# A change to a kernel

A Trainium2 kernel in raw Bass for eight cores. Each change is traced through the code before it is run; then its result is given, and at the end why.

## The inputs

From the reference program:

~~~python
kernel_name = 'mk_seq_postln_d1_jaxref_2048_6a10a5'
~~~

The reference program's inputs, by name, type and shape, before any split over the cores:

~~~text
L0_attn_x: float32 [8, 2048, 2048]
L0_attn_nu_log: float32 [256]
L0_attn_theta_log: float32 [256]
L0_attn_B_re: float32 [256, 2048]
L0_attn_B_im: float32 [256, 2048]
L0_attn_C_re: float32 [2048, 256]
L0_attn_C_im: float32 [2048, 256]
L0_attn_D: float32 [2048]
L0_ffn_norm_w: float32 [2048]
L0_ffn_w_gv: float32 [16384, 2048]
L0_ffn_w_out: float32 [2048, 8192]
~~~

## The kernel

This version passes the check below. Parts that the changes do not touch are left out, as marked.

~~~python
import numpy as np
import ml_dtypes
import concourse.bass as bass
import concourse.mybir as mybir
from concourse.bass_utils import run_bass_kernel_spmd
F32 = mybir.dt.float32
BF16 = mybir.dt.bfloat16
F16 = mybir.dt.float16
F8 = mybir.dt.float8e4
I32 = mybir.dt.int32
AF = mybir.ActivationFunctionType
OP = mybir.AluOpType
AX = mybir.AxisListType
D = 2048
T = 2048
NS = 256
OH = 8192
UN = OH // 128
NC = 4
EPS = 1e-5
QB = 127.0
TWO_PI = 6.283185307179586
RND = 1536.0
OPS = {1: 0, 2: 1, 3: 2, 7: 3, 5: 4, 6: 5, 4: 6}
SEMS = ("vec", "act", "pe", "pool", "d_const", "d_rep", "d_iota", "d_b0", "d_b1", "d_c",
# ... lines 26 to 29 left out
class Count:
    def __init__(self, known):
        self.known, self.at, self.n, self.sem = known, {}, {}, {}
    def did(self, sem, *event):
        self.n[sem] = self.n.get(sem, 0) + 1
        if event:
            self.at[event] = (sem, self.n[sem])
        return self.sem[sem], 1
    def landed(self, sem, *event):
        self.n[sem] = self.n.get(sem, 0) + 16
        if event:
            self.at[event] = (sem, self.n[sem])
        return self.sem[sem], 16
    def when(self, *event):
        sem, value = ("vec", 1) if self.known is None else self.known[event]
        return self.sem[sem], value
    def own(self, sem):
        return self.sem[sem], self.n[sem]
def build_program(known=None):
    nc = bass.Bass("TRN2", target_bir_lowering=False)
    C = Count(known)
    did, landed, when, own = C.did, C.landed, C.when, C.own
    x_h = nc.dram_tensor("x", [T, D], F32, kind="ExternalInput").ap()
    B_h = nc.dram_tensor("B", [128, 16, 512], F32, kind="ExternalInput").ap()
    C_h = nc.dram_tensor("C", [128, 4, D], F32, kind="ExternalInput").ap()
    nul_h = nc.dram_tensor("nul", [128, 2], F32, kind="ExternalInput").ap()
    thl_h = nc.dram_tensor("thl", [128, 2], F32, kind="ExternalInput").ap()
    Dv_h = nc.dram_tensor("Dv", [128, D], F32, kind="ExternalInput").ap()
    nw_h = nc.dram_tensor("nw", [128, D], F32, kind="ExternalInput").ap()
    wg_h = nc.dram_tensor("wg", [4 * UN, 128, 1024], F32, kind="ExternalInput").ap()
    wo_h = nc.dram_tensor("wo", [128, 128, 1024], F32, kind="ExternalInput").ap()
# ... lines 61 to 64 left out
    iota_h = nc.inline_tensor(np.tile(np.arange(1, 513, dtype=np.float32), (128, 1)), "iota").ap()
    x1sp = nc.dram_tensor("x1sp", [16, 128, D], F32, kind="Internal").ap()
    h2sp = nc.dram_tensor("h2sp", [NC, 128, UN, 512], BF16, kind="Internal").ap()
    wca = nc.dram_tensor("wca", [4, 2, 128, 8, 2, 768], F8, kind="Internal").ap()
    wcb = nc.dram_tensor("wcb", [4, 2, 128, 8, 2, 1024], F8, kind="Internal").ap()
    out_h = nc.dram_tensor("out", [T, D], F32, kind="ExternalOutput").ap()
    h2st = h2sp.rearrange("(u h) p j t -> h p u j t", h=2)
    WORDS = 53184
    arena = nc.alloc_sbuf_tensor("arena", [128, WORDS], F32)
    ps = nc.alloc_psum_tensor("ps", [128, 4096], F32)
    def f32(at, n):
        return arena[:, at:at + n]
    def f16(at, n):
        return arena[:, at:at + n // 2].bitcast(F16)
    def b16(at, n):
        return arena[:, at:at + n // 2].bitcast(BF16)
    def f8(at, n):
        return arena[:, at:at + n // 4].bitcast(F8)
    def bank(k):
        return ps[:, k * 512:(k + 1) * 512]
    def pair(k):
        return ps[:, k * 1024:(k + 1) * 1024]
    KB = 52352
    c_id, c_ones, c_idh, c_idb = f32(KB, 128), f32(KB + 128, 128), f16(KB + 256, 128), b16(KB + 320, 128)
    slots = f32(KB + 384, 256)
    def col(k, n=1):
        return arena[:, KB + 640 + k:KB + 640 + k + n]
    nul, thl, pA, pB, mag, gam = col(0, 2), col(2, 2), col(4, 2), col(6, 2), col(8, 2), col(10, 2)
    th, nth, thw, nthw = col(14), col(15), col(16), col(17)
# ... lines 94 to 107 left out
    def car(nh, im):
        return col(84 + nh * 2 + im)
    xT = b16(16384, 8192).rearrange("p (a t) -> p a t", a=16)
    CB = b16(20480, 8192).rearrange("p (s d) -> p s d", s=4)
    XR = [f32(at, 2048) for at in (24576, 26624, 28672, 30720)]
    cosT = [f32(32768 + nh * 1024, 512) for nh in range(2)]
    sinT = [f32(32768 + nh * 1024 + 512, 512) for nh in range(2)]
    H = b16(34816, 2048).rearrange("p (s t) -> p s t", s=4)
    t1, t2, t3, t4 = (f32(35840 + 512 * k, 512) for k in range(4))
    DR, NW, HN = f32(37888, 2048), f32(39936, 2048), f32(41984, 2048)
    iota = HN[:, 0:512]
    Q16 = f16(44032, 2048)
    AB = [f32(45056 + 1024 * k, 1024) for k in range(7)]
    def op_at(o, u):
        return o * 4096 + u * 2048
    def operand(o, u):
        return f16(op_at(o, u), 4096)
    BB = [b16(op_at(3, 1), 4096).rearrange("p (a n) -> p a n", a=8),
          b16(op_at(2, 1), 4096).rearrange("p (a n) -> p a n", a=8)]
    QUAD = {(0, 0): 0, (0, 1): 3, (1, 0): 1, (1, 1): 2}
# ... lines 128 to 130 left out
    RAW = [f32(33280 + 1024 * k, 1024) for k in range(3)]
    SGN = [f16(36352 + 512 * k, 1024) for k in range(2)]
    dqrep = f32(37376, 2048)
    MX, MN = b16(39424, 2048), b16(40448, 2048)
    BS1 = [f32(41472 + 1024 * k, 1024) for k in range(2)]
    BY, BU, BG = (f32(43520 + 1024 * k, 1024) for k in range(3))
    H2 = b16(46592, 2048)
    WRAW = [f32(47616 + 1024 * k, 1024) for k in range(2)]
    QW = [f16(49664 + 512 * k, 1024) for k in range(2)]
    SGW = f16(50688, 1024)
    CMB = [f8(51200 + 448 * k, 1792) for k in range(2)]
    WA = [f8(7168 * k, 12288).rearrange("p (m c o n) -> p m c o n", m=8, c=2, o=3) for k in range(2)]
    WBB = [f8(7168 * k + 3072, 16384).rearrange("p (m c o n) -> p m c o n", m=8, c=2, o=4) for k in range(2)]
    MOVA, MOVB = {1: 0, 2: 1, 6: 2}, {3: 0, 7: 1, 5: 2, 4: 3}
    def xs(b, o):
        return f16(14336 + 7168 * b + 1024 * o, 2048)
    ACC = f32(28672, 8192).rearrange("p (u h d) -> p u h d", u=2, h=2)
    Z = [f32(36864 + 2048 * k, 2048) for k in range(4)]
    TF = [f32(45056, 2048), f32(43008, 2048)]
    HR = [arena[:, 47616 + 1024 * k:47616 + 1024 * (k + 1)] for k in range(3)]
    S2R = [f32(50688 + 512 * k, 512) for k in range(2)]
    DG = f32(51712, 512)
    XO = {1: 0, 2: 1, 7: 2, 4: 3, 5: 4, 6: 5, 3: 6}
    NABS = 4 * UN
    NWA = 128
    def wpos(j, place):
        if j < 22:
            k = j * 6 + place
            return [("sum", k)] if k < NWA else []
        if 23 <= j < 63:
            lo, hi = (j - 23) * NWA // 40, (j - 22) * NWA // 40
            places = (0, 2, 3, 5) if hi - lo == 4 else (0, 2, 5)
            return [("item", lo + places.index(place))] if place in places else []
        return []
    WORDER = [one for j in range(UN) for place in range(6) for one in wpos(j, place)]
    def sync_program(s):
        s.dma_start(out=nul, in_=nul_h[:]).then_inc(*landed("d_const"))
        s.dma_start(out=thl, in_=thl_h[:]).then_inc(*landed("d_const"))
        s.dma_start(out=c_id, in_=id_h[:]).then_inc(*landed("d_const"))
        s.dma_start(out=c_idh, in_=idh_h[:]).then_inc(*landed("d_const"))
        s.dma_start(out=c_idb, in_=idb_h[:]).then_inc(*landed("d_const"))
        s.dma_start(out=c_ones, in_=ones_h[:]).then_inc(*landed("d_const", "const"))
        s.dma_start(out=iota, in_=iota_h[:]).then_inc(*landed("d_iota", "iota"))
        for i in range(4):
            s.dma_start(out=XR[i], in_=x_h[i * 128:(i + 1) * 128, :]).then_inc(*landed(f"d_xa{i}", "x", 0, i))
        s.dma_start(out=DR, in_=Dv_h[:]).then_inc(*landed("d_rep"))
        s.dma_start(out=NW, in_=nw_h[:]).then_inc(*landed("d_rep", "rep"))
        for n in range(NABS):
            if n >= 7:
                s.wait_ge(*when("abs", n - 7))
            s.dma_start(out=AB[n % 7], in_=wg_h[n]).then_inc(*landed(f"d_abs{n % 7}", "ld", n))
        def wgload(n):
            if n < 4 * UN:
                s.dma_start(out=RAW[n % 3], in_=wg_h[n]).then_inc(
                    *landed(f"d_w{n % 3}", "w", n))
        def woload(i):
            if i < len(WORDER):
                kind, k = WORDER[i]
                if i >= 2:
                    s.wait_ge(*when("wused", *WORDER[i - 2]))
                s.dma_start(out=WRAW[i % 2], in_=wo_h[k]).then_inc(
                    *landed(f"d_wo{i % 2}", "wo", kind, k))
        s.wait_ge(*when("H", 3, 1))
        s.wait_ge(*when("mix", 3, 3))
        for n in range(3):
            wgload(n)
        s.wait_ge(*when("abs", NABS - 1))
        for n in range(2, 8):
            s.wait_ge(*when("abs", NABS - n))
        woload(0)
        woload(1)
        i = 2
        for j in range(-1, UN - 1):
            for qd in range(4):
                for place in ((), (0, 1, 2), (3,), (4,))[qd]:
                    if j >= 0 and wpos(j, place):
                        woload(i)
                        i += 1
                s.wait_ge(*when("sg", 4 * (j + 1) + qd))
                wgload(4 * (j + 1) + qd + 3)
            if j >= 0 and wpos(j, 5):
                woload(i)
                i += 1
        def waload(n):
            s.dma_start(out=WA[n % 2].rearrange("p m c o n -> p m (c o n)"),
                        in_=wca[n % 8 // 2, n % 2].rearrange("p m c n -> p m (c n)")).then_inc(
                *landed(f"d_wa{n % 2}", "wa", n))
        def wbload(n):
            s.dma_start(out=WBB[n % 2].rearrange("p m c o n -> p m (c o n)"),
                        in_=wcb[n % 8 // 2, n % 2].rearrange("p m c n -> p m (c n)")).then_inc(
                *landed(f"d_wb{n % 2}", "wb", n))
        def hrload(i):
            m, g = i // 4, i % 4
            c, kq = m // 4, m % 4
            j0 = (32 if g >= 2 else 0) + kq * 8 + (g % 2) * 4
            s.dma_start(out=HR[i % 3].bitcast(BF16), in_=h2sp[c][:, j0:j0 + 4, :].rearrange("p j t -> p (j t)")
                        ).then_inc(*landed(f"d_hr{i % 3}", "hr", i))
        s.wait_ge(*when("wc", NWA - 1))
        s.wait_ge(*when("wc", NWA - 2))
        s.wait_ge(*when("cmb", NWA - 1))
        s.wait_ge(*when("h2st", UN - 2, 0))
        s.wait_ge(*when("h2st", UN - 2, 1))
        for i in range(3):
            hrload(i)
        s.wait_ge(*when("mm", UN - 1, 2))
        waload(0)
        wbload(0)
        s.wait_ge(*when("mm", UN - 1, 3))
        waload(1)
        wbload(1)
        s.wait_ge(*when("h2st", UN - 1, 0))
        s.wait_ge(*when("h2st", UN - 1, 1))
        for i in range(3, 7):
            s.wait_ge(*when("q2", i - 3))
            hrload(i)
        s.wait_ge(*when("am2t", 1))
        for i in range(4):
            s.dma_start(out=Z[i], in_=x1sp[i]).then_inc(*landed(f"d_z{i}", "z1", 0, i))
        for n in range(32):
            c, kq, du = n // 8, n % 8 // 2, n % 2
            if n >= 1 and n + 1 < 32:
                s.wait_ge(*when("om", n - 1, 4))
                wbload(n + 1)
            if n + 2 < 32:
                s.wait_ge(*when("om", n, 2))
                s.wait_ge(*when("om", n, 6))
                waload(n + 2)
            for i in range(7 + n * 2, 9 + n * 2):
                if i < 64:
                    s.wait_ge(*when("q2", i - 3))
                    hrload(i)
        for i in range(4):
            for half in range(2):
                s.wait_ge(*when("fin" if half == 0 else "finb", 3, i))
                s.dma_start(out=out_h[(12 + i) * 128:(13 + i) * 128, half * 1024:(half + 1) * 1024],
                            in_=Z[i][:, half * 1024:(half + 1) * 1024]).then_inc(*landed("d_oh", "oh"))
        for i in range(4):
            s.wait_ge(*when("out", 2, i))
        s.wait_ge(*when("oh"))
    def pool_program(g):
        for k in range(2):
            g.dma_start(out=BB[k], in_=B_h[:, 8 * k:8 * k + 8, :]).then_inc(*landed(f"d_b{k}", "b", k))
        g.dma_start(out=CB, in_=C_h[:]).then_inc(*landed("d_c", "c"))
        g.wait_ge(*when("rep"))
        g.tensor_scalar(DR, DR, 1.0, None, OP.add).then_inc(*did("pool", "dr"))
        for c in range(NC):
            for i in range(4):
                g.wait_ge(*when("xt", c, i, 3))
                g.wait_ge(*own("pool"))
                g.tensor_tensor(XR[i], XR[i], DR, OP.mult).then_inc(*did("pool", "xd", c, i))
            for i in range(4):
                k = c * 4 + i
                g.wait_ge(*when("x1", c, i))
                g.dma_start(out=x1sp[k], in_=XR[i]).then_inc(*landed(f"d_st{i}", "x1st", c, i))
                if k:
                    g.wait_ge(*when("q", (k - 1) // 4, (k - 1) % 4))
                if k == 0:
                    g.wait_ge(*when("trig", 3))
                g.tensor_tensor(HN, XR[i], NW, OP.mult).then_inc(*did("pool", "hn", c, i))
                if c + 1 < NC and i:
                    g.wait_ge(*when("x1st", c, i - 1))
                    g.wait_ge(*when("hn", c, i - 1))
                    r0 = (c + 1) * 512 + (i - 1) * 128
                    g.dma_start(out=XR[i - 1], in_=x_h[r0:r0 + 128, :]).then_inc(
                        *landed(f"d_xb{i - 1}", "x", c + 1, i - 1))
            if c + 1 < NC:
                g.wait_ge(*when("x1st", c, 3))
                g.wait_ge(*own("pool"))
                r0 = (c + 1) * 512 + 3 * 128
                g.dma_start(out=XR[3], in_=x_h[r0:r0 + 128, :]).then_inc(*landed("d_xb3", "x", c + 1, 3))
        def combine(k):
            q11, q12, q21, q22 = (QW[k % 2][:, 256 * i:256 * (i + 1)] for i in range(4))
            y11, y21, t2_, y22, t3_, t1_, t4_ = (CMB[k % 2][:, 256 * i:256 * (i + 1)] for i in range(7))
            g.wait_ge(*when("wadd", k))
            if k >= 2:
                g.wait_ge(*when("wc", k - 2))
            g.tensor_tensor(t1_, q12, q11, OP.subtract, saturate=False).then_inc(*did("pool"))
            g.tensor_copy(y11, q11, saturate=False).then_inc(*did("pool"))
            g.tensor_tensor(t3_, q22, q12, OP.subtract, saturate=False).then_inc(*did("pool"))
            g.wait_ge(*own("pool"))
            g.tensor_tensor(t2_, q22, t1_, OP.subtract, saturate=False).then_inc(*did("pool"))
            g.tensor_copy(y21, q21, saturate=False).then_inc(*did("pool"))
            g.tensor_copy(y22, q22, saturate=False).then_inc(*did("pool"))
            g.wait_ge(*own("pool"))
            g.tensor_tensor(t4_, q21, t2_, OP.subtract, saturate=False).then_inc(*did("pool", "cmb", k))
            g.wait_ge(*own("pool"))
            mm, du, ch = k // 4, k // 2 % 2, k % 2
            g.dma_start(out=wca[mm // 8, du][:, mm % 8, ch, :], in_=CMB[k % 2][:, 0:768]).then_inc(
                *landed(f"d_wc{k % 2}"))
            g.dma_start(out=wcb[mm // 8, du][:, mm % 8, ch, :], in_=CMB[k % 2][:, 768:1792]).then_inc(
                *landed(f"d_wc{k % 2}", "wc", k))
        def h2store(j, h):
            g.wait_ge(*when("h2", j, h))
            g.dma_start(out=h2st[h][:, :, j, :], in_=H2[:, h * 1024:(h + 1) * 1024].rearrange(
                "p (u t) -> p u t", u=2)).then_inc(*landed(f"d_h2{h}", "h2st", j, h))
        def combine_at(j, place):
            for kind, k in wpos(j, place):
                if kind == "item":
                    combine(k)
        for j in range(UN + 1):
            if j:
                combine_at(j - 1, 5)
                h2store(j - 1, 0)
            if j < UN:
                combine_at(j, 0)
            if j:
                h2store(j - 1, 1)
            if j < UN:
                combine_at(j, 2)
                combine_at(j, 3)
        for c in range(NC - 1):
            for i in range(4):
                g.wait_ge(*when("fin", c, i))
                k = c * 4 + i
                g.dma_start(out=out_h[k * 128:(k + 1) * 128, :], in_=Z[i]).then_inc(
                    *landed(f"d_out{i}", "out", c, i))
            for i in range(4):
                g.wait_ge(*when("out", c, i))
                g.dma_start(out=Z[i], in_=x1sp[c * 4 + 4 + i]).then_inc(*landed(f"d_zb{i}", "z1", c + 1, i))
    def act_program(a):
        abs_at = [0]
        def abs_sum(count):
            for n in range(abs_at[0], min(abs_at[0] + count, NABS)):
                a.wait_ge(*when("ld", n))
                a.activation(AB[n % 7], AB[n % 7], AF.Abs, accum_out=slots[:, n:n + 1]).then_inc(
                    *did("act", "abs", n))
            abs_at[0] = min(abs_at[0] + count, NABS)
        def x_evict(c, i, g):
            a.wait_ge(*when("xt", c, i, g))
            if c and i == 0 and g == 0:
                a.wait_ge(*when("bu", c - 1, 3))
            a.activation(xT[:, 4 * g:4 * g + 4, i * 128:(i + 1) * 128],
                         bank(4 + g % 2).rearrange("p (a t) -> p a t", a=4), AF.Copy).then_inc(
                *did("act", "xe", c, i, g))
        def q_evict(c, i, kh):
            u, h = c // 2, c % 2
            a.wait_ge(*when("qt", c, i, kh))
            if c == 3:
                a.wait_ge(*when("bu", 3, 3))
            a.activation(operand(QUAD[kh, h], u).rearrange("p (a t) -> p a t", a=8)[:, :, i * 128:(i + 1) * 128],
                         bank(6 + kh).bitcast(F16).rearrange("p (a t) -> p a t", a=8), AF.Copy,
                         bias=-RND).then_inc(*did("act", "qe", c, i, kh))
        def root(c, i):
            k = i % 2
            a.wait_ge(*when("var", c, i))
            a.activation(sq[k], sq[k], AF.Sqrt).then_inc(*did("act", "root", c, i))
# ... lines 377 to 433 left out
        def sign(j, qd):
            if j >= UN:
                return
            n = 4 * j + qd
            dst = (SX11, SX12, SX21, SX22[j % 2])[qd]
            a.wait_ge(*when("w", n))
            if n == 0:
                a.wait_ge(*when("th"))
                a.wait_ge(*when("hn", 3, 3))
            if qd == 0 and j:
                a.wait_ge(*when("mm", j - 1, 1))
                a.wait_ge(*when("S3", j - 1))
            elif qd == 1 and j:
                a.wait_ge(*when("mm", j - 1, 2))
                a.wait_ge(*when("S4", j - 1))
            elif qd == 2 and j:
                a.wait_ge(*when("mm", j - 1, 7))
            elif qd == 3 and j >= 2:
                a.wait_ge(*when("mm", j - 2, 4))
            a.activation(dst, RAW[n % 3], AF.Sign, bias=nth).then_inc(*did("act"))
            if n >= 2:
                a.wait_ge(*when("qa", n - 2))
            a.activation(SGN[n % 2], RAW[n % 3], AF.Sign, bias=th).then_inc(*did("act", "sg", n))
        def wplace(j, place):
            for kind, k in wpos(j, place):
                raw = WRAW[WORDER.index((kind, k)) % 2]
                a.wait_ge(*when("wo", kind, k))
                if kind == "sum":
# ... lines 462 to 466 left out
                if k >= 2:
                    a.wait_ge(*when("cmb", k - 2))
                a.activation(QW[k % 2], raw, AF.Sign, bias=nthw).then_inc(*did("act"))
                if k:
# ... lines 471 to 474 left out
        for j in range(UN + 1):
            if j < UN:
                a.wait_ge(*when("mm", j, 1))
                if j >= 2:
                    a.wait_ge(*when("h2", j - 2, 0))
# ... lines 480 to 488 left out
            wplace(j, 0)
            a.wait_ge(*when("mm", j, 6))
            if j:
                a.wait_ge(*when("h2", j - 1, 0))
            a.activation(BY, pair(j % 2), AF.Copy).then_inc(*did("act", "y", j))
            wplace(j, 2)
            sign(j + 1, 1)
            a.wait_ge(*when("g11", j))
            a.activation(BS1[j % 2], BS1[j % 2], AF.Silu).then_inc(*did("act", "silu11", j))
            wplace(j, 3)
            sign(j + 1, 2)
            a.wait_ge(*when("mm", j, 5))
            if j:
                a.wait_ge(*when("h2", j - 1, 1))
            a.activation(BU, pair(j % 2), AF.Copy).then_inc(*did("act", "u", j))
            sign(j + 1, 3)
            wplace(j, 5)
        def s2rep(c):
            a.wait_ge(*when("s2mm", c))
            if c >= 2:
                a.wait_ge(*when("hs", (c - 1) * 16 - 1))
            else:
                a.wait_ge(*when("wc", NWA - 1))
                a.wait_ge(*when("wc", NWA - 2))
            a.activation(S2R[c % 2], bank(0) if c == 0 else bank(4), AF.Copy).then_inc(*did("act", "s2r", c))
        def round2(i):
            a.wait_ge(*when("hs", i))
            a.activation(HR[i % 3].bitcast(F16), TF[i % 2 if i < 4 else 0], AF.Copy, bias=RND).then_inc(*did("act", "rd", i))
        def root2(c, i):
            a.wait_ge(*when("var2", c, i))
            a.activation(sq2[i], sq2[i], AF.Sqrt).then_inc(*did("act", "root2", c, i))
        def final(c, i):
            a.wait_ge(*when("nm", c, i))
            z_ = Z[i] if c < 3 else Z[i][:, 0:1024]
            a.activation(z_, z_, AF.Identity, bias=nm2[i], scale=rc2[i]).then_inc(*did("act", "fin", c, i))
        s2rep(0)
        for i in range(4):
            round2(i)
        for n in range(32):
            m, c = n // 2, n // 8
            if n % 8 == 5 and c + 1 < NC:
                s2rep(c + 1)
            if n % 8 == 5 and c:
                for i in range(4):
                    root2(c - 1, i)
            if m + 1 < 16:
                if n % 2 == 0:
                    for i in range(3):
                        round2(4 * (m + 1) + i)
                else:
                    round2(4 * (m + 1) + 3)
            if n % 8 == 5 and c:
                for i in range(4):
                    final(c - 1, i)
        root2(3, 0)
        for i in range(4):
            if i < 3:
                root2(3, i + 1)
            final(3, i)
    def pe_program(t):
        def x_transpose(c, i):
            t.wait_ge(*when("x", c, i))
            for g in range(4):
                n = (c * 4 + i) * 4 + g
                if n >= 2:
                    t.wait_ge(*when("xe", (n - 2) // 16, (n - 2) // 4 % 4, (n - 2) % 4))
                for k in range(4):
                    at = (4 * g + k) * 128
                    r = t.transpose(bank(4 + g % 2)[:, k * 128:(k + 1) * 128], XR[i][:, at:at + 128], c_id)
                r.then_inc(*did("pe", "xt", c, i, g))
        def q_transpose(c, i):
            t.wait_ge(*when("q", c, i))
            k0 = c * 4 + i
            for kh in range(2):
                if k0:
                    t.wait_ge(*when("qe", (k0 - 1) // 4, (k0 - 1) % 4, kh))
                for k in range(8):
                    at = (8 * kh + k) * 128
                    r = t.transpose(bank(6 + kh).bitcast(F16)[:, k * 128:(k + 1) * 128], Q16[:, at:at + 128], c_idh)
                r.then_inc(*did("pe", "qt", c, i, kh))
        def mix(c, i):
            if i == 0:
                t.wait_ge(*when("H", c, 1))
                if c == 0:
                    t.wait_ge(*when("c"))
            else:
                t.wait_ge(*when("z", c, i - 1))
            for dg in range(4):
                for st in range(4):
                    r = t.matmul(bank(dg), H[:, st, i * 128:(i + 1) * 128], CB[:, st, dg * 512:(dg + 1) * 512],
                                 start=(st == 0), stop=(st == 3))
            r.then_inc(*did("pe", "mix", c, i))
# ... lines 581 to 615 left out
        def lhs(j, p):
            return {1: SX11, 2: SX12, 3: SS4[j % 2], 4: SX22[j % 2], 5: SS1, 6: SS2, 7: SX21}[p]
        def gv(j, p):
            dst = pair({1: j % 2, 3: j % 2, 5: j % 2, 6: j % 2, 2: 2, 4: 3, 7: 3}[p])
            for kt in range(8):
                for u in range(2):
                    r = t.matmul(dst[:, u * 512:(u + 1) * 512], lhs(j, p)[:, kt * 128:(kt + 1) * 128],
                                 operand(OPS[p], u)[:, kt * 512:(kt + 1) * 512],
                                 start=(kt == 0 and p in (1, 2, 7)), stop=(kt == 7), skip_group_check=p in (3, 4, 5, 6))
            r.then_inc(*did("pe", "mm", j, p))
        for c in range(NC):
            t.wait_ge(*when("dqr", c))
# ... lines 628 to 667 left out
        def s2mm(c):
            t.wait_ge(*when("diag2", c))
            if c == 0:
                t.wait_ge(*when("g12", UN - 2))
            t.matmul(bank(0) if c == 0 else bank(4), c_ones, DG, start=True, stop=True).then_inc(
                *did("pe", "s2mm", c))
        def om(n, p):
            dst = pair({1: n % 2, 3: n % 2, 5: n % 2, 6: n % 2, 2: 2, 4: 3, 7: 3}[p])
            x_ = xs(n // 2 % 2, XO[p])
            for mm in range(8):
                w_ = WA[n % 2][:, mm, :, MOVA[p], :] if p in MOVA else WBB[n % 2][:, mm, :, MOVB[p], :]
                for u in range(2):
                    r = t.matmul(dst[:, u * 512:(u + 1) * 512].rearrange("p (c n) -> p c n", c=2),
                                 x_[:, (mm * 2 + u) * 128:(mm * 2 + u + 1) * 128], w_,
                                 start=(mm == 0 and p in (1, 2, 7)), stop=(mm == 7),
                                 skip_group_check=p in (3, 4, 5, 6))
            r.then_inc(*did("pe", "om", n, p))
# ... lines 685 to 691 left out
        for n in range(33):
            m = n // 2
            if n < 32:
                t.wait_ge(*when("wa", n))
                t.wait_ge(*when("q2", 4 * m + 1))
                if n == 0:
                    t.wait_ge(*when("s2r", 0))
# ... lines 699 to 709 left out
            if n == 0:
                t.wait_ge(*when("q2", 3))
                om(n, 2)
            t.wait_ge(*when("C2", m, 2))
            t.wait_ge(*when("a11a", n))
            om(n, 6)
            if n:
                t.wait_ge(*when("a11b", n - 1))
                if n % 8 == 5 and n // 8 + 1 < NC:
                    s2mm(n // 8 + 1)
                    t.wait_ge(*when("s2r", n // 8 + 1))
# ... lines 721 to 730 left out
    def vec_program(v):
        def after():
            v.wait_ge(*own("vec"))
        v.wait_ge(*when("p2"))
        v.tensor_scalar(pB, pB, 1.0, None, OP.add).then_inc(*did("vec", "v1"))
        v.wait_ge(*when("p3"))
        v.tensor_scalar(pA, nul, 0.0, None, OP.max).then_inc(*did("vec"))
        after()
        v.tensor_tensor(pA, pA, pB, OP.add).then_inc(*did("vec", "v3"))
        v.wait_ge(*when("p7"))
        v.tensor_scalar(gam, gam, -1.0, 1.0, OP.mult, OP.add).then_inc(*did("vec"))
        after()
        v.tensor_scalar(gam, gam, 0.0, None, OP.max).then_inc(*did("vec", "v5"))
        v.wait_ge(*when("theta"))
        v.wait_ge(*when("iota"))
        v.tensor_scalar(thl, thl, 1.0 / TWO_PI, None, OP.mult).then_inc(*did("vec"))
# ... lines 747 to 753 left out
            v.tensor_copy(t2.bitcast(I32), t1).then_inc(*did("vec"))
# ... lines 755 to 757 left out
            v.tensor_copy(t3, t2.bitcast(I32)).then_inc(*did("vec"))
            after()
            v.tensor_tensor(t1, t1, t3, OP.subtract).then_inc(*did("vec"))
            after()
            v.scalar_tensor_tensor(t3, t1, 0.5, t1, OP.is_gt, OP.subtract).then_inc(*did("vec", "frac", k))
# ... lines 763 to 772 left out
            v.scalar_tensor_tensor(t1, br, g, co, OP.mult, OP.mult).then_inc(*did("vec"))
            v.wait_ge(*when("bu", c, 2 + nh))
            v.scalar_tensor_tensor(t2, bi, g, si, OP.mult, OP.mult).then_inc(*did("vec"))
            v.scalar_tensor_tensor(t3, br, g, si, OP.mult, OP.mult).then_inc(*did("vec"))
            v.scalar_tensor_tensor(t4, bi, g, co, OP.mult, OP.mult).then_inc(*did("vec"))
            after()
            v.tensor_tensor(t1, t1, t2, OP.add).then_inc(*did("vec"))
            v.tensor_tensor(t3, t3, t4, OP.subtract).then_inc(*did("vec"))
            after()
            v.tensor_tensor_scan(t2, a_col, t1, 0.0 if c == 0 else car(nh, 0), OP.mult, OP.add).then_inc(*did("vec"))
            v.tensor_tensor_scan(t4, a_col, t3, 0.0 if c == 0 else car(nh, 1), OP.mult, OP.add).then_inc(*did("vec"))
            after()
            v.tensor_tensor(t1, t2, co, OP.mult).then_inc(*did("vec"))
            v.tensor_tensor(t3, t4, si, OP.mult).then_inc(*did("vec"))
# ... lines 787 to 789 left out
            v.tensor_tensor(H[:, nh, :], t1, t3, OP.add).then_inc(*did("vec"))
            v.tensor_tensor(car(nh, 0), t1[:, 511:512], t3[:, 511:512], OP.add).then_inc(*did("vec"))
            after()
            v.tensor_tensor(t1, t4, co, OP.mult).then_inc(*did("vec"))
            v.tensor_tensor(t3, t2, si, OP.mult).then_inc(*did("vec"))
            after()
            v.tensor_tensor(H[:, 2 + nh, :], t1, t3, OP.subtract).then_inc(*did("vec"))
            v.tensor_tensor(car(nh, 1), t1[:, 511:512], t3[:, 511:512], OP.subtract).then_inc(*did("vec", "H", c, nh))
# ... lines 798 to 801 left out
            v.tensor_tensor(XR[i], XR[i], ps[:, 0:2048], OP.add).then_inc(*did("vec", "z", c, i))
# ... lines 803 to 808 left out
            v.tensor_scalar(sq[k][:, 0:1], mv[k][:, 1:2], EPS, None, OP.add).then_inc(*did("vec"))
# ... lines 810 to 812 left out
        def norm_apply(c, i):
            k = i % 2
            v.wait_ge(*when("root", c, i))
            v.reciprocal(rc[k], sq[k]).then_inc(*did("vec"))
            after()
            v.tensor_tensor(rr[k], sq[k][:, 0:1], rc[k][:, 1:2], OP.mult).then_inc(*did("vec"))
            v.tensor_scalar(XR[i], XR[i], mv[k][:, 0:1], rc[k][:, 0:1], OP.subtract, OP.mult).then_inc(
                *did("vec", "x1", c, i))
# ... lines 821 to 825 left out
            v.tensor_reduce(mabs[k], HN, AX.X, OP.max, apply_absolute_value=True).then_inc(*did("vec"))
            after()
            v.tensor_scalar(a_i, mabs[k], rr[k], 1e-5, OP.mult, OP.max).then_inc(*did("vec"))
# ... lines 829 to 831 left out
            v.tensor_scalar(sc[k], tmpc[k], rr[k], QB, OP.mult, OP.mult).then_inc(*did("vec"))
# ... lines 833 to 835 left out
            v.tensor_scalar(Q16, HN, sc[k], RND, OP.mult, OP.add).then_inc(*did("vec", "q", c, i))
# ... lines 837 to 863 left out
            v.tensor_tensor(T1, Y12, Y11, OP.subtract).then_inc(*did("vec"))
            after()
            v.tensor_tensor(T2, Y22, T1, OP.subtract).then_inc(*did("vec"))
            v.tensor_tensor(Y12, Y22, Y12, OP.subtract).then_inc(*did("vec"))
            after()
            v.tensor_tensor(T4, Y21, T2, OP.subtract).then_inc(*did("vec", "T4"))
# ... lines 870 to 872 left out
        v.tensor_scalar(th, bank(7)[:, 0:1], 1.0 / (D * 2.0 * OH), 1e-5, OP.mult, OP.max).then_inc(*did("vec"))
        after()
        v.tensor_scalar(nth, th, -0.5, None, OP.mult).then_inc(*did("vec"))
        after()
        v.tensor_scalar(th, th, 0.5, None, OP.mult).then_inc(*did("vec", "th"))
        after()
        def qadd(j, qd):
            if j >= UN:
                return
            n = 4 * j + qd
            dst = (SX11, SX12, SX21, SX22[j % 2])[qd]
            v.wait_ge(*when("sg", n))
            v.tensor_tensor(dst, dst, SGN[n % 2], OP.add).then_inc(*did("vec", "qa", n))
        def combos(j):
            after()
            if j:
                v.wait_ge(*when("mm", j - 1, 5))
            v.tensor_tensor(SS1, SX21, SX22[j % 2], OP.add).then_inc(*did("vec", "S1", j))
            after()
            if j:
                v.wait_ge(*when("mm", j - 1, 6))
            v.tensor_tensor(SS2, SS1, SX11, OP.subtract).then_inc(*did("vec", "S2", j))
            v.tensor_tensor(SX21, SX11, SX21, OP.subtract).then_inc(*did("vec", "S3", j))
            after()
            if j >= 2:
                v.wait_ge(*when("mm", j - 2, 3))
            v.tensor_tensor(SS4[j % 2], SX12, SS2, OP.subtract).then_inc(*did("vec", "S4", j))
        def wadd(j, place):
            for kind, k in wpos(j, place):
                if kind == "item":
                    v.wait_ge(*when("wused", kind, k))
                    v.tensor_tensor(QW[k % 2], QW[k % 2], SGW, OP.add).then_inc(*did("vec", "wadd", k))
        def wabs(j, place):
            for kind, k in wpos(j, place):
                if kind == "sum":
                    v.wait_ge(*when("wo", kind, k))
                    v.tensor_reduce(slots[:, k:k + 1], WRAW[WORDER.index((kind, k)) % 2], AX.X, OP.add,
                                    apply_absolute_value=True).then_inc(*did("vec", "wused", kind, k))
        def largest(lo, hi, part):
            after()
            v.tensor_tensor(MX[:, lo:hi], MX[:, lo:hi], H2[:, lo:hi], OP.max).then_inc(*did("vec"))
            v.tensor_tensor(MN[:, lo:hi], MN[:, lo:hi], H2[:, lo:hi], OP.min).then_inc(*did("vec"))
            after()
            v.tensor_scalar(MN[:, lo:hi], MN[:, lo:hi], -1.0, None, OP.mult).then_inc(*did("vec"))
            after()
            v.tensor_tensor(MX[:, lo:hi], MX[:, lo:hi], MN[:, lo:hi], OP.max).then_inc(*did("vec", "mx2", part))
        qadd(0, 0)
        v.wait_ge(*when("dqr", 3))
        v.tensor_scalar(dqrep, dqrep, th, 1.0 / QB, OP.mult, OP.mult).then_inc(*did("vec"))
        v.tensor_scalar(dqv, am, th, 1.0 / QB, OP.mult, OP.mult).then_inc(*did("vec", "dqv"))
        qadd(0, 1)
        qadd(0, 2)
        for j in range(UN + 1):
            if j:
                v.wait_ge(*when("mm", j - 1, 7))
                v.wait_ge(*when("u", j - 1))
                v.tensor_tensor(BU, BU, pair(3), OP.add).then_inc(*did("vec", "c22", j - 1))
# ... lines 930 to 932 left out
            if j:
                wadd(j - 1, 5)
                v.wait_ge(*when("mm", j - 1, 3))
                after()
                v.tensor_tensor(BG, pair((j - 1) % 2), dqrep[:, 1024:2048], OP.mult).then_inc(*did("vec", "g12", j - 1))
                v.wait_ge(*when("mm", j - 1, 4))
                v.wait_ge(*when("y", j - 1))
                v.tensor_tensor(BY, BY, pair(3), OP.add).then_inc(*did("vec", "c21", j - 1))
# ... lines 941 to 944 left out
                v.tensor_tensor(H2[:, 0:1024], BY, BS1[(j - 1) % 2], OP.mult).then_inc(*did("vec", "h2", j - 1, 0))
# ... lines 946 to 954 left out
                v.tensor_tensor(H2[:, 1024:2048], BU, BG, OP.mult).then_inc(*did("vec", "h2", j - 1, 1))
            if j == UN:
                break
            qadd(j + 1, 0)
            v.wait_ge(*when("mm", j, 2))
            v.wait_ge(*when("s1", j))
            v.tensor_tensor(BS1[j % 2], BS1[j % 2], pair(2), OP.add).then_inc(*did("vec", "c11", j))
            after()
            v.tensor_tensor(BS1[j % 2], BS1[j % 2], dqrep[:, 0:1024], OP.mult).then_inc(*did("vec", "g11", j))
            if j == 22:
                v.wait_ge(*when("wused", "sum", NWA - 1))
                v.wait_ge(*when("wused", "sum", NWA - 2))
                v.reduce_sum(wtot, slots[:, 0:NWA], axis=AX.X).then_inc(*did("vec", "osum"))
                v.wait_ge(*when("otot"))
                v.tensor_scalar(thw, pair(3)[:, 0:1], 1.0 / (D * float(OH)), 1e-5, OP.mult, OP.max).then_inc(
                    *did("vec"))
                after()
                v.tensor_scalar(nthw, thw, -0.5, None, OP.mult).then_inc(*did("vec"))
                after()
                v.tensor_scalar(thw, thw, 0.5, None, OP.mult).then_inc(*did("vec", "thw"))
# ... lines 975 to 978 left out
                v.tensor_tensor(MX, MX if j > 1 else H2, H2, OP.max).then_inc(*did("vec"))
# ... lines 980 to 983 left out
                after()
                v.tensor_tensor(MN, MN if j > 1 else H2, H2, OP.min).then_inc(*did("vec", "mxn", j - 1))
        def scales2(part):
            tiles = [(4, 0, 0)] if part == 0 else [(6, 0, 2), (6, 4, 1), (7, 0, 3)]
            v.wait_ge(*when("mxt", part))
            for where, k, c in tiles:
                v.tensor_reduce(s2c[:, c * 4:c * 4 + 4],
                                bank(where).bitcast(BF16).rearrange("p (k t) -> p k t", k=8)[:, k:k + 4, :],
                                AX.X, OP.max).then_inc(*did("vec", "am2t", part))
            lo, hi = (0, 4) if part == 0 else (4, 16)
            s_, d_, q_ = s2c[:, lo:hi], dq2[:, lo:hi], dqv[:, lo:hi]
            after()
            v.tensor_tensor(d_, s_, q_, OP.mult).then_inc(*did("vec"))
            after()
            v.tensor_scalar(d_, d_, 1e-5, None, OP.max).then_inc(*did("vec"))
            after()
            v.reciprocal(s_, d_).then_inc(*did("vec"))
            after()
            v.tensor_tensor(s_, s_, q_, OP.mult).then_inc(*did("vec"))
            after()
            v.tensor_scalar(s_, s_, QB, None, OP.mult).then_inc(*did("vec"))
            v.tensor_scalar(d_, d_, thw, 0.5 / QB, OP.mult, OP.mult).then_inc(*did("vec"))
        def diag2(c):
            if c:
                v.wait_ge(*when("s2mm", c - 1))
            after()
            for i in range(4):
                n = c * 4 + i
                v.tensor_scalar(DG[:, i * 128:(i + 1) * 128], c_id, s2c[:, n:n + 1], None, OP.mult).then_inc(
                    *did("vec", "diag2", c))
        def scale2(i):
            m = i // 4
            v.wait_ge(*when("hr", i))
            if i == 0:
                v.wait_ge(*when("h2st", UN - 1, 0))
                v.wait_ge(*when("h2st", UN - 1, 1))
            if i % 16 == 0:
                v.wait_ge(*when("s2r", m // 4))
            if i >= 4:
                v.wait_ge(*when("rd", i - 1))
            elif i >= 2:
                v.wait_ge(*when("rd", i - 2))
            tf = TF[i % 2 if i < 4 else 0]
            for half in range(2):
                src = HR[i % 3].bitcast(BF16).rearrange("p (j t) -> p j t", j=4)[:, 2 * half:2 * half + 2, :]
                rep = S2R[m // 4 % 2].rearrange("p (o t) -> p o t", o=1).broadcast_to([128, 2, 512])
                v.tensor_tensor(tf[:, half * 1024:(half + 1) * 1024].rearrange("p (j t) -> p j t", j=2), src, rep,
                                OP.mult).then_inc(*did("vec", "hs", i))
        def whole2(i):
            m, g = i // 4, i % 4
            kh, mm = g // 2, (g % 2) * 4
            v.wait_ge(*when("rd", i))
            if m >= 2:
                v.wait_ge(*when("om", 2 * (m - 2) + 1, 4))
            elif m == 0 and g == 0:
                v.wait_ge(*when("mm", UN - 1, 4))
            for h in range(2):
                src = HR[i % 3].bitcast(F16).rearrange("p (j u h t) -> p j u h t", j=4, u=2, h=2)[:, :, :, h, :]
                dst = xs(m % 2, 2 * h + kh).rearrange("p (j u t) -> p j u t", j=8, u=2)[:, mm:mm + 4, :, :]
                v.tensor_scalar(dst, src, -RND, None, OP.add).then_inc(*did("vec", "q2", i))
        def combos2(m, first):
            X11, X12, X21, X22, S1, S2, S4 = (xs(m % 2, o) for o in range(7))
            after()
            if first:
                v.tensor_tensor(S1, X21, X22, OP.add).then_inc(*did("vec", "C2", m, 1))
                after()
                v.tensor_tensor(S2, S1, X11, OP.subtract).then_inc(*did("vec", "C2", m, 2))
            else:
                v.tensor_tensor(S4, X12, S2, OP.subtract).then_inc(*did("vec", "C2", m, 3))
                v.tensor_tensor(X21, X11, X21, OP.subtract).then_inc(*did("vec", "C2", m, 4))
        def acc(n, h, dh):
            at = (n % 2) * 1024 + dh * 512
            return ACC[:, :, h, at:at + 512]
        def take(n, p, bankpair, h, dh, name, first):
            src = pair(bankpair).rearrange("p (u d) -> p u d", u=2)
            v.wait_ge(*when("om", n, p))
            after()
            if first:
                v.tensor_copy(acc(n, h, dh), src).then_inc(*did("vec", name, n))
            else:
                v.tensor_tensor(acc(n, h, dh), acc(n, h, dh), src, OP.add).then_inc(*did("vec", name, n))
        stat2 = [slots[:, 24 * i:24 * i + 24] for i in range(4)]
        def residual(c, du, i):
            n = c * 4 + i
            z_ = Z[i][:, du * 1024:(du + 1) * 1024]
            v.wait_ge(*when("z1", c, i))
            v.scalar_tensor_tensor(z_, ACC[:, i // 2, i % 2, du * 1024:(du + 1) * 1024], dq2[:, n:n + 1], z_,
                                   OP.mult, OP.add).then_inc(*did("vec", "res", c, du))
        def half_stats(i, du):
            for g in range(2 * du, 2 * du + 2):
                v.bn_stats(stat2[i][:, 6 * g:6 * g + 6], Z[i][:, 512 * g:512 * (g + 1)]).then_inc(*did("vec"))
        def last_var(c, i):
            after()
            v.bn_aggr(mv2[i], stat2[i]).then_inc(*did("vec"))
            after()
            v.tensor_scalar(sq2[i], mv2[i][:, 1:2], EPS / 4, None, OP.add).then_inc(*did("vec", "var2", c, i))
        def last_stats(c, i):
            after()
            if i == 0 and c:
                v.wait_ge(*when("fin", c - 1, 3))
            half_stats(i, 0)
            half_stats(i, 1)
            last_var(c, i)
        def last_cols(c, i):
            v.wait_ge(*when("root2", c, i))
            v.reciprocal(rc2[i], sq2[i]).then_inc(*did("vec"))
            after()
            v.scalar_tensor_tensor(nm2[i], mv2[i][:, 0:1], -1.0, rc2[i], OP.mult, OP.mult).then_inc(
                *did("vec", "nm", c, i))
# ... lines 1093 to 1107 left out
        for n in range(33):
# ... lines 1109 to 1134 left out
                if even:
                    whole2(4 * m + 4)
                    scale2(4 * m + 5)
                else:
                    whole2(4 * m + 7)
            if n % 8 == 7:
                after()
                residual(c, 0, 0)
                residual(c, 0, 2)
            if n:
                take(n, 6, n % 2, 1, 0, "a21a", f1)
            if more:
                if even:
                    whole2(4 * m + 5)
                    scale2(4 * m + 6)
                else:
                    combos2(m + 1, True)
            if n % 8 == 7:
                residual(c, 0, 1)
                residual(c, 0, 3)
            if n % 8 == 0 and c:
                residual(c - 1, 1, 0)
                residual(c - 1, 1, 2)
            if 1 <= n % 8 <= 4 and c:
                last_stats(c - 1, n % 8 - 1)
            if n % 8 == 5 and c:
                for i in range(4):
                    last_cols(c - 1, i)
            take(n, 2, 2, 0, 0, "a11b", False)
            if more and not even:
                combos2(m + 1, False)
            if n % 8 == 0 and c:
                residual(c - 1, 1, 1)
                residual(c - 1, 1, 3)
            if n == 31:
                after()
                v.wait_ge(*when("fin", 2, 3))
                for i in range(4):
                    half_stats(i, 0)
            if n % 8 == 4 and c + 1 < NC:
                diag2(c + 1)
        def last_apply(i):
            z_ = Z[i][:, 1024:2048]
            after()
            v.tensor_scalar(z_, z_, rc2[i], nm2[i], OP.mult, OP.add).then_inc(*did("vec", "finb", 3, i))
        for i in range(4):
            after()
            residual(3, 1, i)
            after()
            half_stats(i, 1)
            last_var(3, i)
            if i:
                last_cols(3, i - 1)
                last_apply(i - 1)
        last_cols(3, 3)
        last_apply(3)
    held = [nc.semaphore(name) for name in SEMS]
# ... lines 1192 to 1199 left out
    for one in reversed(held):
        one.__exit__(None, None, None)
    return nc, C.at
_CACHE = {}
def kernel(L0_attn_x, L0_attn_nu_log, L0_attn_theta_log, L0_attn_B_re,
# ... lines 1205 to 1207 left out
    BATCH = x.shape[0]
# ... lines 1209 to 1229 left out
    for bb in range(BATCH):
        out[bb] = np.asarray(res.results[bb]["out"])
    return out
~~~

## The check

Each version is built for the chip and then run in the instruction-level simulator with its race detector on. The run must end, and the outputs must be finite and agree with the reference within bounds. A version can fail by a data race, a semaphore race, a deadlock, NaN or inf, wrong values, a read of memory that it has not written, or a refusal by the build. The simulator fills memory that was never written with NaN and refuses most reads of bytes that still belong to an earlier tile.

## Change 1, to the kernel above

~~~diff
--- before.py
+++ after.py
@@ -163,6 +163,10 @@
             return [("item", lo + places.index(place))] if place in places else []
         return []
     WORDER = [one for j in range(UN) for place in range(6) for one in wpos(j, place)]
+    def hidden(i):
+        m, g = i // 4, i % 4
+        j0 = (32 if g >= 2 else 0) + m % 4 * 8 + (g % 2) * 4
+        return h2sp[m // 4][:, j0:j0 + 4, :].rearrange("p j t -> p (j t)")
     def sync_program(s):
         s.dma_start(out=nul, in_=nul_h[:]).then_inc(*landed("d_const"))
         s.dma_start(out=thl, in_=thl_h[:]).then_inc(*landed("d_const"))
@@ -190,6 +194,17 @@
                     s.wait_ge(*when("wused", *WORDER[i - 2]))
                 s.dma_start(out=WRAW[i % 2], in_=wo_h[k]).then_inc(
                     *landed(f"d_wo{i % 2}", "wo", kind, k))
+        def wcstore(k):
+            mm, du, ch = k // 4, k // 2 % 2, k % 2
+            s.wait_ge(*when("cmb", k))
+            s.dma_start(out=wca[mm // 8, du][:, mm % 8, ch, :], in_=CMB[k % 2][:, 0:768]).then_inc(
+                *landed(f"d_wc{k % 2}"))
+            s.dma_start(out=wcb[mm // 8, du][:, mm % 8, ch, :], in_=CMB[k % 2][:, 768:1792]).then_inc(
+                *landed(f"d_wc{k % 2}", "wc", k))
+        def wopiece(i):
+            woload(i)
+            if i < len(WORDER) and WORDER[i][0] == "item" and WORDER[i][1] >= 4:
+                wcstore(WORDER[i][1] - 4)
         s.wait_ge(*when("H", 3, 1))
         s.wait_ge(*when("mix", 3, 3))
         for n in range(3):
@@ -204,12 +219,12 @@
             for qd in range(4):
                 for place in ((), (0, 1, 2), (3,), (4,))[qd]:
                     if j >= 0 and wpos(j, place):
-                        woload(i)
+                        wopiece(i)
                         i += 1
                 s.wait_ge(*when("sg", 4 * (j + 1) + qd))
                 wgload(4 * (j + 1) + qd + 3)
             if j >= 0 and wpos(j, 5):
-                woload(i)
+                wopiece(i)
                 i += 1
         def waload(n):
             s.dma_start(out=WA[n % 2].rearrange("p m c o n -> p m (c o n)"),
@@ -220,14 +235,11 @@
                         in_=wcb[n % 8 // 2, n % 2].rearrange("p m c n -> p m (c n)")).then_inc(
                 *landed(f"d_wb{n % 2}", "wb", n))
         def hrload(i):
-            m, g = i // 4, i % 4
-            c, kq = m // 4, m % 4
-            j0 = (32 if g >= 2 else 0) + kq * 8 + (g % 2) * 4
-            s.dma_start(out=HR[i % 3].bitcast(BF16), in_=h2sp[c][:, j0:j0 + 4, :].rearrange("p j t -> p (j t)")
-                        ).then_inc(*landed(f"d_hr{i % 3}", "hr", i))
+            s.dma_start(out=HR[i % 3].bitcast(BF16), in_=hidden(i)).then_inc(*landed(f"d_hr{i % 3}", "hr", i))
+        for k in range(NWA - 4, NWA):
+            wcstore(k)
         s.wait_ge(*when("wc", NWA - 1))
         s.wait_ge(*when("wc", NWA - 2))
-        s.wait_ge(*when("cmb", NWA - 1))
         s.wait_ge(*when("h2st", UN - 2, 0))
         s.wait_ge(*when("h2st", UN - 2, 1))
         for i in range(3):
@@ -240,9 +252,6 @@
         wbload(1)
         s.wait_ge(*when("h2st", UN - 1, 0))
         s.wait_ge(*when("h2st", UN - 1, 1))
-        for i in range(3, 7):
-            s.wait_ge(*when("q2", i - 3))
-            hrload(i)
         s.wait_ge(*when("am2t", 1))
         for i in range(4):
             s.dma_start(out=Z[i], in_=x1sp[i]).then_inc(*landed(f"d_z{i}", "z1", 0, i))
@@ -255,10 +264,6 @@
                 s.wait_ge(*when("om", n, 2))
                 s.wait_ge(*when("om", n, 6))
                 waload(n + 2)
-            for i in range(7 + n * 2, 9 + n * 2):
-                if i < 64:
-                    s.wait_ge(*when("q2", i - 3))
-                    hrload(i)
         for i in range(4):
             for half in range(2):
                 s.wait_ge(*when("fin" if half == 0 else "finb", 3, i))
@@ -314,11 +319,6 @@
             g.wait_ge(*own("pool"))
             g.tensor_tensor(t4_, q21, t2_, OP.subtract, saturate=False).then_inc(*did("pool", "cmb", k))
             g.wait_ge(*own("pool"))
-            mm, du, ch = k // 4, k // 2 % 2, k % 2
-            g.dma_start(out=wca[mm // 8, du][:, mm % 8, ch, :], in_=CMB[k % 2][:, 0:768]).then_inc(
-                *landed(f"d_wc{k % 2}"))
-            g.dma_start(out=wcb[mm // 8, du][:, mm % 8, ch, :], in_=CMB[k % 2][:, 768:1792]).then_inc(
-                *landed(f"d_wc{k % 2}", "wc", k))
         def h2store(j, h):
             g.wait_ge(*when("h2", j, h))
             g.dma_start(out=h2st[h][:, :, j, :], in_=H2[:, h * 1024:(h + 1) * 1024].rearrange(
@@ -339,14 +339,16 @@
                 combine_at(j, 2)
                 combine_at(j, 3)
         for c in range(NC - 1):
-            for i in range(4):
-                g.wait_ge(*when("fin", c, i))
-                k = c * 4 + i
-                g.dma_start(out=out_h[k * 128:(k + 1) * 128, :], in_=Z[i]).then_inc(
-                    *landed(f"d_out{i}", "out", c, i))
-            for i in range(4):
-                g.wait_ge(*when("out", c, i))
-                g.dma_start(out=Z[i], in_=x1sp[c * 4 + 4 + i]).then_inc(*landed(f"d_zb{i}", "z1", c + 1, i))
+            for i in range(5):
+                if i < 4:
+                    g.wait_ge(*when("fin", c, i))
+                    k = c * 4 + i
+                    g.dma_start(out=out_h[k * 128:(k + 1) * 128, :], in_=Z[i]).then_inc(
+                        *landed(f"d_out{i}", "out", c, i))
+                if i:
+                    g.wait_ge(*when("out", c, i - 1))
+                    g.dma_start(out=Z[i - 1], in_=x1sp[c * 4 + 3 + i]).then_inc(
+                        *landed(f"d_zb{i - 1}", "z1", c + 1, i - 1))
     def act_program(a):
         abs_at = [0]
         def abs_sum(count):
@@ -514,6 +516,10 @@
         def round2(i):
             a.wait_ge(*when("hs", i))
             a.activation(HR[i % 3].bitcast(F16), TF[i % 2 if i < 4 else 0], AF.Copy, bias=RND).then_inc(*did("act", "rd", i))
+            if i and i + 2 < 64:
+                a.wait_ge(*when("q2", i - 1))
+                a.dma_start(out=HR[(i + 2) % 3].bitcast(BF16), in_=hidden(i + 2)).then_inc(
+                    *landed(f"d_hr{(i + 2) % 3}", "hr", i + 2))
         def root2(c, i):
             a.wait_ge(*when("var2", c, i))
             a.activation(sq2[i], sq2[i], AF.Sqrt).then_inc(*did("act", "root2", c, i))
@@ -528,18 +534,16 @@
             m, c = n // 2, n // 8
             if n % 8 == 5 and c + 1 < NC:
                 s2rep(c + 1)
-            if n % 8 == 5 and c:
-                for i in range(4):
-                    root2(c - 1, i)
+            if 2 <= n % 8 <= 5 and c:
+                root2(c - 1, n % 8 - 2)
             if m + 1 < 16:
                 if n % 2 == 0:
                     for i in range(3):
                         round2(4 * (m + 1) + i)
                 else:
                     round2(4 * (m + 1) + 3)
-            if n % 8 == 5 and c:
-                for i in range(4):
-                    final(c - 1, i)
+            if 2 <= n % 8 <= 5 and c:
+                final(c - 1, n % 8 - 2)
         root2(3, 0)
         for i in range(4):
             if i < 3:
@@ -1006,6 +1010,9 @@
         def diag2(c):
             if c:
                 v.wait_ge(*when("s2mm", c - 1))
+            else:
+                v.wait_ge(*when("wc", NWA - 1))
+                v.wait_ge(*when("wc", NWA - 2))
             after()
             for i in range(4):
                 n = c * 4 + i
@@ -1157,9 +1164,8 @@
                 residual(c - 1, 1, 2)
             if 1 <= n % 8 <= 4 and c:
                 last_stats(c - 1, n % 8 - 1)
-            if n % 8 == 5 and c:
-                for i in range(4):
-                    last_cols(c - 1, i)
+            if 2 <= n % 8 <= 5 and c:
+                last_cols(c - 1, n % 8 - 2)
             take(n, 2, 2, 0, 0, "a11b", False)
             if more and not even:
                 combos2(m + 1, False)
~~~

### Trace

1. Hunks in order.
 - `hidden(i)`: names the h2sp slice that `hrload` spelled out.
 - `wcstore(k)`, `wopiece(i)`: the CMB-to-wca/wcb stores (sems d_wc0/1) move from the pool queue to the sync queue, tied to the WRAW loads.
 - The sync loop calls `wopiece`; after it come `wcstore(124..127)`; the explicit `cmb` 127 wait goes.
 - `hrload` 3..63 leave sync, with their `q2` waits; `round2` on act issues them (HR, d_hr0..2).
 - Pool's Z store/reload loop is interleaved.
 - `root2`, `final`, `last_cols` spread over n%8 = 2..5.
 - `diag2(0)` gains two `wc` waits.

2. `hidden`. For i=15: m=3, g=3, j0=32+24+4=60, chunk 0. The old text gave kq=3 and the same 60. For i=63: m=15, chunk 3, j0=60. Identical.

3. Can the moved stores deadlock? WORDER[0..1] are loaded ahead, so at item k's place sync loads item k+2 and then stores k-2. `woload` first waits `wused` of item k; `wcstore(k-2)` waits `cmb` k-2. Pool's `combine(k)` waits `wadd` k, which already follows `wused` k, and `wc` k-2. Act's `wplace(k)` waits `cmb` k-2 before writing QW, so sync's new wait repeats one that act already makes ahead of the signs following it.
 First trip: items 0..3 are loaded without a store; item 4 brings store 0 at item 2's place, and `combine(2)` needs exactly `wc` 0.
 Middle: item 60 is loaded at item 58's place, with store 56; `combine(58)` wants `wc` 56.

4. The tail. For j=62, lo=39*128//40=124 and hi=128, so items 124..127 stand at places 0,2,3,5. At 124 and 125 sync loads items 126 and 127 and stores 122 and 123. At 126 and 127 `i < len(WORDER)` is false and nothing is stored. `combine(126)` needs `wc` 124, issued only after the loop, hence after `sg` 255. Does `sg` 255 need `combine(126)`? Act's item 126 needs `cmb` 124, and item 127 needs `cmb` 125 after sign(63,3). The H2 stores of j=61 on pool are both ahead of `combine(125)`, since `h2store(j - 1, 1)` precedes place 2. The printed lines show no route back. Sync then runs stores 124, 125; `combine(126)` proceeds, then store 126; `combine(127)` at pool's j=63 follows with `wc` 125. The missing part of `sign`/`wplace` is not guessed at.

5. d_wc values: each k adds 16+16 to d_wc{k%2}, so `wc` k is 32*(k//2+1). Store k+2 follows `cmb` k+2, which waited for `wc` k; two stores never share the count in flight ambiguously. The Trainium skill warns that two in-flight DMAs on one semaphore blur an intermediate count; here the full sum of both is the value waited for. CMB[k%2] is complete before the store because pool waits `own("pool")` before `t4_`, and `cmb` counts the last write.

6. Is `wc` 127 still enough for HR 0..2? HR[2] is 49664..50688, which is QW. `wcstore(127)` itself waits `cmb` 127, so the dropped line is subsumed.

7. `diag2(0)`: DG is 51712..52224 and CMB[1] is 51648..52096, an overlap of 384 words with store 127's source. The new waits for `wc` 126 and 127 close it. No cycle: `wadd` 127 is in vec iteration 63, ahead of the finished hidden maxima that `scales2` consumes.

8. HR loads on act. After `round2(i)`, act waits `q2` i-1 and loads i+2 into HR[(i-1)%3]. i=1 loads 3 into HR[0] after `q2` 0; i=61 loads 63. All of 3..63 appear once. `q2` records the second of two writes, so both reads of the slot are over. The h2sp bytes: `scale2(0)` waits `h2st` 63 on both halves before `hs` 0, and `round2(0)` waits `hs` 0.

9. Does act's new wait stall? It needs `whole2(i-1)` before `rd` i+1. Vec can only need `rd` i+1 through `scale2(i+2)`, which needs HR load i+2 and therefore `q2` i-1, or through `whole2(i+1)`, later. At n=4: round2(14) waits `q2` 13, and vec runs `whole2(13)` before `scale2(14)`; `s2rep(1)` at n=5 follows. Not circular.

10. d_hr counts: slot 0 receives load 0 from sync, then load 3 from act. `Count` numbers in tracing order, so hr 0 = 16 and hr 3 = 32 if sync is traced before act. The calls are left out; the functions stand in that order. Load 3 itself follows `q2` 0, which follows hr 0.

11. What else did the removed sync waits hold? Before, sync passed `q2` 0..3 ahead of the Z loads. Z[3] is 43008..45056 and TF[1] is also `f32(43008,2048)`, used by scale2/round2 for i=1 and 3. Now the Z[3] load follows `h2st` 63 and `am2t` 1. `am2t` 1 comes from `scales2(1)` on vec, whose call is in the omitted lines. If that call follows `whole2(3)`, then `rd` 3 is ordered ahead and the load is safe; if it stands before, the DMA races with TF[1]. Printed evidence: part 1 only feeds chunks 1..3 and uses banks 6 and 7, which p=7 and p=4 need late, so a late call is natural, though unproved. The place stays open.

12. `Z[0..2]` (36864..43008) lie over SGN[1], dqrep, MX, MN and BS1; `am2t` 1 and `h2st` 63 still stand for those.

13. Pool interleave, c=0: out 0; out 1, reload Z[0] after `out` 0; ... i=4 reloads Z[3] after `out` 3. Index c*4+3+i with i=1 is c*4+4, for Z[0]. Right. `residual` waits `z1`.

14. Norm spread, chunk 0: vec n=9 does stats 0; n=10 stats 1, then cols 0, waiting `root2` 0. Act at n=10 issues root2 0 first (var2 from n=9), then round2 24..26, then `final` 0 waiting `nm` 0. n=13: act `s2rep(2)` needs `diag2(2)` from vec n=12, then root2 3, round2 31, final 3. Buffers sq2/rc2/nm2/mv2 are per i. For the next chunk, `last_stats` at i=0 waits `fin` (c-1,3), ahead of rewriting those columns. At n=31 `half_stats` waits `fin` 2,3, issued by act at n=29. All satisfied.

15. Weighing. The store move, HR handoff and norm spread are ordered by printed waits. The riskiest new access is the Z[3] load over TF[1], left with `s.wait_ge(*when("am2t", 1))`; that closes it only if `scales2(1)` runs after the third rounding is consumed, which is omitted. No certain fault follows from the printed lines; the forecast is a pass, with a data race on TF[1] as the main alternative.

Verdict before the run: it passes the check (chance of passing: 64 in 100).

### Result

The version passed the check. It also gave the right result on a Trainium2 chip.

## Why change 1 passed

A near version failed with a data race:

~~~text
RaceCondition: Single-core race (core 0)
WRITE(arena) without proper synchronization with prior op READ(arena) that updates d_wc1 to 2032, but this WRITE only waited on d_wc1 >= 2016. The prior op is SDMA packets on HWDGE queue of SP (qSPDynamicHW) engines 0,1,2,3,4,5,6,7,8,9,10,11,12,13,14,15 (#1035 on engine 0).
Prior Instruction I-1977 :  SP DMACopy out=[dt.float8e4@wca_set+11021568:[[12288, 128], [1, 768]]] in=[dt.float8e4@arena_set+206592:[[212736, 128], [1, 768]]] queue=qSPDynamicHW mode=Copy oob_is_err=True cce_op=AluOpType.bypass single_packet=False ant_dge_precooked=True  update:S[d_wc1]+=16
[cut]
~~~

From that version to this one:

~~~diff
--- before.py
+++ after.py
@@ -1011,4 +1011,7 @@
             if c:
                 v.wait_ge(*when("s2mm", c - 1))
+            else:
+                v.wait_ge(*when("wc", NWA - 1))
+                v.wait_ge(*when("wc", NWA - 2))
             after()
             for i in range(4):
~~~

The likeliest place to break was the reuse of CMB[1]. CMB[1] holds words 51648 to 52096 and DG holds 51712 to 52224, so the two share 384 words. The change moves the stores out of CMB to the sync queue, and the last four are issued only after sync's weight loop, by `wcstore(k)`. Program order on vec does not order a DMA's read of its source; a wait for the full count does. That rule comes from the Trainium skill's DMA page.

In this version `diag2(0)` waits `wc` 127 and `wc` 126 before it writes DG.

The near version lacks exactly those two lines. In its message the reader starts at byte 206592, which is word 51648, and takes 768 fp8 elements from CMB[1]. It raises d_wc1 to 2032, and the blamed write had waited only for 2016. Item k ends at 32*(k//2+1): item 125 gives 2016 and item 127 gives 2048, so 2032 is item 127's first store. The message as cut does not name the write. The two added lines change only what `diag2(0)` waits for, and the other printed later writer of words in CMB[1], S2R[1] in `s2rep(1)`, already waits `wc` 127, so the write is DG's. The `wc` 127 wait closes the overlap; CMB[0] ends at 51648 and does not touch DG. What protected DG when pool issued the stores is not in the printed lines.

The trace in hindsight. Step 7 decided it: 384 shared words, closed by the new waits in `diag2(0)`. Step 5's formula gives the message's 2016 for item 125.

No step that the forecast rests on proves false. Step 4 counts `sign` among the missing parts, but its body is printed in full.

Step 4 leaves the left-out lines of `wplace` and of act's loop unseen, step 10 assumes the order of the left-out calls, and step 11 guesses where `scales2(1)` is called. The pass settles these for the checker: no deadlock, no wrong d_hr count, and no race reported between the Z[3] load and TF[1]. A right result on the chip agrees, but one run does not prove the Z[3] order. Step 15 ranked that load as riskiest; the run's evidence points to step 7's overlap.

To carry over. When DMA stores out of a buffer move to another queue, list every later writer of the same bytes under any name, and check that waits, its own or earlier ones, order each behind the last store.
